# A change to a kernel

A Trainium2 kernel in Tile. Each change is traced through the code before it is run; then its result is given, and at the end why.

## The reference

~~~python
import numpy as np
import jax
import jax.numpy as jnp
def _softmax(x, axis=-1):
    return jax.nn.softmax(x, axis=axis)
def _gelu(x):
    return jax.nn.gelu(x, approximate=True)
def _silu(x):
    return jax.nn.silu(x)
def _sigmoid(x):
    return jax.nn.sigmoid(x)
def _layernorm(x, axis=-1, eps=1e-05):
    m = jnp.mean(x, axis=axis, keepdims=True)
    v = jnp.var(x, axis=axis, keepdims=True)
    return (x - m) / jnp.sqrt(v + eps)
def _scatter_add(tgt, idx, src, axis=0):
    return tgt.at[idx].add(src)
def _segment_sum(src, seg, n):
    return jax.ops.segment_sum(src, seg, n)
kernel_name = 'mk_gnn_resnorm_d2_gnn_r16_177302'
def setup_inputs(seed: int=0):
    np.random.seed(seed)
    _w = jnp.asarray
    def _rec_inputs():
        import jax
        import jax.numpy as jnp
        _gk = jax.random.key(seed)
        x = -0.0001126 + 1 * jax.random.normal(jax.random.fold_in(_gk, 1), (6250, 256), jnp.float32)
        src = jax.random.randint(jax.random.fold_in(_gk, 2), (100000,), 0, 6250, jnp.int32)
        dst = jax.random.randint(jax.random.fold_in(_gk, 3), (100000,), 0, 6250, jnp.int32)
        _o = jnp.argsort(dst, stable=True)
        src = src[_o]
        dst = dst[_o]
        return (x, src, dst)
    x, src, dst = _rec_inputs()
    def _L0_gnn_setup():
        import jax, jax.numpy as jnp
        import numpy as np
        H, C = (4, 64)
        NEG_SLOPE = 0.2
        def _gatv2_layer(x, src, dst, n, Wl, Wr, att, b):
            xl = (x @ Wl).reshape(n, H, C)
            xr = (x @ Wr).reshape(n, H, C)
            e = jax.nn.leaky_relu(xl[src] + xr[dst], NEG_SLOPE)
            logits = jnp.einsum('ehc,hc->eh', e, att)
            m = jax.ops.segment_max(logits, dst, num_segments=n)
            ex = jnp.exp(logits - m[dst])
            denom = jax.ops.segment_sum(ex, dst, num_segments=n)
            alpha = ex / (denom[dst] + 1e-16)
            msg = xl[src] * alpha[:, :, None]
            out = jax.ops.segment_sum(msg, dst, num_segments=n)
            return out.reshape(n, H * C) + b
        key = jax.random.key(seed)
        ks = jax.random.split(key, 10)
        N, E, F = (1875, 30000, 256)
        x = jax.random.normal(ks[0], (N, F), dtype=jnp.float32)
        edge_index = jax.random.randint(ks[1], (2, E), 0, N, dtype=jnp.int64)
        s = 1.0 / np.sqrt(F)
        def w(k, shape):
            return jax.random.uniform(k, shape, jnp.float32, -s, s)
        return {'x': x, 'edge_index': edge_index, 'Wl1': w(ks[2], (F, H * C)), 'Wr1': w(ks[3], (F, H * C)), 'att1': w(ks[4], (H, C)), 'b1': jnp.zeros((H * C,), jnp.float32), 'Wl2': w(ks[5], (F, H * C)), 'Wr2': w(ks[6], (F, H * C)), 'att2': w(ks[7], (H, C)), 'b2': jnp.zeros((H * C,), jnp.float32)}
    _L0_gnn_all = _L0_gnn_setup()
    _L0_gnn_in = {k: v for k, v in _L0_gnn_all.items() if k in ('Wl1', 'Wr1', 'att1', 'b1', 'Wl2', 'Wr2', 'att2', 'b2')}
    del _L0_gnn_all
    def _L1_gnn_setup():
        import jax, jax.numpy as jnp
        import numpy as np
        ALPHA = 0.2
        N_NODES, N_EDGES, N_FEAT, N_HID, N_HEADS = (3125, 50000, 256, 32, 8)
        key = jax.random.key(seed)
        k_h, k_w, k_a, k_s, k_d = jax.random.split(key, 5)
        h = jax.random.normal(k_h, (N_NODES, N_FEAT), dtype=jnp.float32)
        W = jax.random.normal(k_w, (N_HEADS, N_FEAT, N_HID), dtype=jnp.float32) * 0.05
        a = jax.random.normal(k_a, (N_HEADS, 2 * N_HID), dtype=jnp.float32) * 0.05
        src = jax.random.randint(k_s, (N_EDGES,), 0, N_NODES, dtype=jnp.int32)
        dst = jax.random.randint(k_d, (N_EDGES,), 0, N_NODES, dtype=jnp.int32)
        return {'h': h, 'W': W, 'a': a, 'src': src, 'dst': dst}
    _L1_gnn_all = _L1_gnn_setup()
    _L1_gnn_in = {k: v for k, v in _L1_gnn_all.items() if k in ('W', 'a')}
    del _L1_gnn_all
    return {'x': x, 'src': src, 'dst': dst, 'L0_gnn_Wl1': _L0_gnn_in['Wl1'], 'L0_gnn_Wr1': _L0_gnn_in['Wr1'], 'L0_gnn_att1': _L0_gnn_in['att1'], 'L0_gnn_b1': _L0_gnn_in['b1'], 'L0_gnn_Wl2': _L0_gnn_in['Wl2'], 'L0_gnn_Wr2': _L0_gnn_in['Wr2'], 'L0_gnn_att2': _L0_gnn_in['att2'], 'L0_gnn_b2': _L0_gnn_in['b2'], 'L1_gnn_W': _L1_gnn_in['W'], 'L1_gnn_a': _L1_gnn_in['a']}
def reference(x, src, dst, L0_gnn_Wl1, L0_gnn_Wr1, L0_gnn_att1, L0_gnn_b1, L0_gnn_Wl2, L0_gnn_Wr2, L0_gnn_att2, L0_gnn_b2, L1_gnn_W, L1_gnn_a):
    import jax
    import jax.numpy as jnp
    def _L0_gnn_ref(x, edge_index, Wl1, Wr1, att1, b1, Wl2, Wr2, att2, b2):
        import jax, jax.numpy as jnp
        import numpy as np
        H, C = (4, 64)
        NEG_SLOPE = 0.2
        def _gatv2_layer(x, src, dst, n, Wl, Wr, att, b):
            xl = (x @ Wl).reshape(n, H, C)
            xr = (x @ Wr).reshape(n, H, C)
            e = jax.nn.leaky_relu(xl[src] + xr[dst], NEG_SLOPE)
            logits = jnp.einsum('ehc,hc->eh', e, att)
            m = jax.ops.segment_max(logits, dst, num_segments=n)
            ex = jnp.exp(logits - m[dst])
            denom = jax.ops.segment_sum(ex, dst, num_segments=n)
            alpha = ex / (denom[dst] + 1e-16)
            msg = xl[src] * alpha[:, :, None]
            out = jax.ops.segment_sum(msg, dst, num_segments=n)
            return out.reshape(n, H * C) + b
        n = x.shape[0]
        loops = jnp.arange(n, dtype=edge_index.dtype)
        src = jnp.concatenate([edge_index[0], loops])
        dst = jnp.concatenate([edge_index[1], loops])
        h = _gatv2_layer(x, src, dst, n, Wl1, Wr1, att1, b1)
        h = jax.nn.elu(h)
        h = _gatv2_layer(h, src, dst, n, Wl2, Wr2, att2, b2)
        return h
    def _L1_gnn_ref(h, W, a, src, dst):
        import jax, jax.numpy as jnp
        import numpy as np
        ALPHA = 0.2
        N_NODES, N_EDGES, N_FEAT, N_HID, N_HEADS = (3125, 50000, 256, 32, 8)
        N = h.shape[0]
        H, _, D = W.shape
        Wh = jnp.einsum('nf,hfd->hnd', h, W)
        a1, a2 = (a[:, :D], a[:, D:])
        s1 = jnp.einsum('hnd,hd->hn', Wh, a1)
        s2 = jnp.einsum('hnd,hd->hn', Wh, a2)
        e = jax.nn.leaky_relu(s1[:, src] + s2[:, dst], ALPHA)
        seg_max = jax.vmap(lambda x: jax.ops.segment_max(x, dst, num_segments=N))(e)
        ex = jnp.exp(e - seg_max[:, dst])
        denom = jax.vmap(lambda x: jax.ops.segment_sum(x, dst, num_segments=N))(ex)
        attn = ex / denom[:, dst]
        msg = attn[:, :, None] * Wh[:, src]
        out = jax.vmap(lambda m: jax.ops.segment_sum(m, dst, num_segments=N))(msg)
        return jnp.transpose(out, (1, 0, 2)).reshape(N, H * D)
    edge_index = jnp.stack([src, dst])
    x = _layernorm(x + _L0_gnn_ref(x, edge_index, L0_gnn_Wl1, L0_gnn_Wr1, L0_gnn_att1, L0_gnn_b1, L0_gnn_Wl2, L0_gnn_Wr2, L0_gnn_att2, L0_gnn_b2), axis=-1)
    x = _layernorm(x + _L1_gnn_ref(x, L1_gnn_W, L1_gnn_a, src, dst), axis=-1)
    return x
_drawn_inputs = setup_inputs
def setup_inputs(seed=0):
    import zlib
    import numpy as np
    out = dict(_drawn_inputs(seed))
    spreads = {'L0_gnn_b1': (0.0, 0.1), 'L0_gnn_b2': (0.0, 0.1)}
    factors = {'L0_gnn_Wr1': 36.158, 'L0_gnn_att1': 8.0, 'L0_gnn_Wr2': 64.0, 'L0_gnn_att2': 64.0}
    for name, (base, spread) in spreads.items():
        noise = np.random.default_rng([zlib.crc32(name.encode()), seed]).standard_normal(out[name].shape)
        drawn = base * np.exp(spread * noise) if base else spread * noise
        out[name] = jnp.asarray(drawn.astype(out[name].dtype))
    for name, factor in factors.items():
        out[name] = (out[name] * factor).astype(out[name].dtype)
    return out
~~~

## The kernel

This version passes the check below. Parts that the changes do not touch are left out, as marked.

~~~python
import math
from contextlib import ExitStack
import concourse.bass as bass
import concourse.tile as tile
from concourse import mybir
from concourse._compat import with_exitstack
# ... lines 7 to 12 stand in the diff
AX = mybir.AxisListType
PSUM = bass.MemoryType.PSUM
DRAM = bass.MemoryType.DRAM
P = 128
BIG = 1.5e38
SLOPE = 0.2
EPS = 1e-5
FAR = 1 << 20
RUNS = 64
EARLY = (14, 12, 11)
LATE = 4
def columns(E, N, NB):
# ... lines 25 to 35 left out
    for b in range(NB):
        most = P * b
        cols.append(next(
            c for c in range(199) if (over[c] + 3.5 * sd[c] <= most if b else over[c] < 0.01)
        ))
    low = max((c for c in range(199) if N - over[c] <= P // 4), default=0)
    high = next(c for c in range(199) if over[c] <= P // 4)
    pmf += [0.0] * 200
    held = next(
# ... lines 45 to 48 left out
    assert cols[1] <= held < cols[0]
    return cols, low, high, held
@with_exitstack
def tile_general_path(
# ... lines 53 to 60 left out
    b1: bass.AP,
# ... lines 62 to 68 left out
):
    nc = tc.nc
    N, F = x.shape
    E = src.shape[0]
    H2, D2 = att1.shape
    H1, _, D1 = w3.shape
    NB = -(-N // P)
    NP = NB * P
    assert F == 2 * P and N < NP
    T = 8
    KE = -(-E // (P * T)) * T
# ... lines 80 to 84 left out
    consts = ctx.enter_context(tc.tile_pool(name="consts", bufs=1))
    pairs_d = dram.tile([EP, 2], I32, name="pairs_d")
    last_d = dram.tile([NP, 1], I32, name="last_d")
# ... lines 88 to 98 left out
    nc.gpsimd.iota(diff, pattern=[[1, P]], base=0, channel_multiplier=-1,
                   allow_small_or_imprecise_dtypes=True)
# ... lines 101 to 103 left out
    nc.vector.tensor_scalar(above, diff, 0.0, None, op0=OP.is_gt)
    pos1 = consts.tile([P, 1], F32, name="pos1")
    nc.gpsimd.iota(pos1, pattern=[[0, 1]], base=1, channel_multiplier=1,
                   allow_small_or_imprecise_dtypes=True)
# ... lines 108 to 118 left out
    for i, (wl, wr) in enumerate(((wl1, wr1), (wl2, wr2))):
# ... lines 120 to 129 left out
    att = [spread(f"att{i}", a, [[1, F]]) for i, a in enumerate((att1, att2))]
    bias = [spread(f"bias{i}", b, [[1, F]]) for i, b in enumerate((b1, b2))]
    a_src = spread("a_src", a3[:, :D1], [[2 * D1, H1], [1, D1]])
    a_dst = spread("a_dst", a3[:, D1:], [[2 * D1, H1], [1, D1]])
    last_i = consts.tile([P, NB], I32, name="last_i")
    src_s = consts.tile([P, KE], I32, name="src_s")
    dst_s = consts.tile([P, KE], I32, name="dst_s")
# ... lines 137 to 166 left out
    with ExitStack() as es:
        one = es.enter_context(tc.tile_pool(name="sort_one", bufs=1))
        work = es.enter_context(tc.tile_pool(name="sort_work", bufs=2))
        dense = es.enter_context(tc.tile_pool(name="dense0", bufs=2))
        ps = es.enter_context(tc.tile_pool(name="sort_ps", bufs=1, space=PSUM))
# ... lines 172 to 174 left out
        for name, ap, pad in (("src_e", src, 0), ("dst_e", dst, N)):
            t = one.tile([P, KE], I32, name=name)
# ... lines 177 to 187 left out
        pairs = one.tile([P, KE, 2], I32, name="pairs")
# ... lines 189 to 192 left out
        part_i = one.tile([P, KE], I32, name="part_i")
# ... lines 194 to 196 left out
        part_h = one.tile([P, KE], I32, name="part_h")
        nc.vector.tensor_single_scalar(part_h, dst_e, 7, op=OP.logical_shift_right)
# ... lines 199 to 201 left out
        nc.gpsimd.iota(steps, pattern=[[1, P]], base=0, channel_multiplier=0,
                       allow_small_or_imprecise_dtypes=True)
        ones = one.tile([P, P], F32, name="ones")
        nc.vector.memset(ones, 1.0)
        def one_hots(g):
            s = slice(g * T, (g + 1) * T)
            oh_lo = work.tile([P, T, P], BF16, name="oh_lo")
            nc.vector.tensor_tensor(
                oh_lo, steps[:, None, :].to_broadcast([P, T, P]),
                lo[:, s].unsqueeze(2).to_broadcast([P, T, P]), op=OP.is_equal,
            )
            oh_hi = work.tile([P, T, NB], BF16, name="oh_hi")
            nc.vector.tensor_tensor(
                oh_hi, steps[:, None, :NB].to_broadcast([P, T, NB]),
                hi[:, s].unsqueeze(2).to_broadcast([P, T, NB]), op=OP.is_equal,
            )
            return oh_lo, oh_hi
        ph = ps.tile([P, NB], F32, name="ph")
        for g in range(NG):
            oh_lo, oh_hi = one_hots(g)
            for t in range(T):
                nc.tensor.matmul(ph, oh_lo[:, t, :], oh_hi[:, t, :],
                                 start=g == 0 and t == 0, stop=g == NG - 1 and t == T - 1)
        count = one.tile([P, NB], F32, name="count")
        nc.vector.tensor_copy(count, ph)
        pc = ps.tile([P, 2, NB], F32, name="ph")
        nc.tensor.matmul(pc[:, 0, :], ones, count, start=True, stop=True)
        nc.tensor.matmul(pc[:, 1, :], above, count, start=True, stop=True)
# ... lines 230 to 232 left out
        nc.vector.tensor_tensor_scan(upto, ones[:, :NB], block, 0.0, op0=OP.mult, op1=OP.add)
# ... lines 234 to 238 left out
        nc.vector.scalar_tensor_tensor(last, start[:, 0, :], -1.0, count, op0=OP.add, op1=OP.add)
        none = one.tile([P, NB], F32, name="none")
        nc.vector.tensor_scalar(none, count, 0.0, float(FAR), op0=OP.is_equal, op1=OP.mult)
# ... lines 242 to 245 left out
        last_t = one.tile([NB, P], I32, name="last_t")
# ... lines 247 to 249 left out
        for g in range(NG):
            s = slice(g * T, (g + 1) * T)
            oh_lo, oh_hi = one_hots(g)
            pa = ps.tile([P, T, P], BF16, name="pa")
            pn = ps.tile([P, T, NB], F32, name="pn")
            for t in range(T):
                nc.tensor.transpose(pa[:, t, :], oh_lo[:, t, :], identb)
                nc.tensor.matmul(pn[:, t, :], oh_lo[:, t, :], oh_hi[:, t, :], start=True, stop=True)
# ... lines 258 to 260 left out
            for t in range(T):
                to = start[:, t + 1, :] if t + 1 < T else after[:, 0, :]
                nc.vector.tensor_add(to, start[:, t, :], pn[:, t, :])
# ... lines 264 to 268 left out
            nc.vector.tensor_mul(picked, px, oh_hi)
            base = work.tile([P, T], F32, name="base")
            nc.vector.reduce_sum(base, picked, axis=AX.X)
            for t0 in range(0, T, 4):
# ... lines 273 to 276 left out
                for t in range(4):
                    c = g * T + t0 + t
                    equal = work.tile([P, P], F32, name="equal")
                    nc.vector.scalar_tensor_tensor(
                        equal, pk[:, t, :], key[:, c : c + 1], below,
                        op0=OP.is_equal, op1=OP.mult, accum_out=within[:, c : c + 1],
                    )
            place = work.tile([P, T], I32, name="place", bufs=4)
# ... lines 285 to 300 left out
        one = es.enter_context(tc.tile_pool(name="runs", bufs=1))
        ps = es.enter_context(tc.tile_pool(name="runs_ps", bufs=1, space=PSUM))
# ... lines 303 to 332 left out
        nc.vector.tensor_scalar(tail_node, t1, over, float(FAR), op0=OP.mult, op1=OP.add)
# ... lines 334 to 341 left out
        nc.vector.tensor_scalar(tail_to, t2, is_last, float(FAR), op0=OP.mult, op1=OP.add)
    def per_head(t, H, D):
        return t.rearrange("p (h d) -> p h d", h=H)
    def edge_phase(tag, H, D, tab_d, tab_w, other_d, other_w, acc_d, logits):
        W = H * (D + 1)
        S = T + 1
        with ExitStack() as es:
# ... lines 349 to 361 left out
            for g in range(NG):
# ... lines 363 to 399 left out
                for t in range(T):
                    c = g * T + t
                    nc.vector.scalar_tensor_tensor(
                        acc[:, t, :W], prev if t == 0 else acc[:, t - 1, :W], goes[:, c : c + 1],
                        msg[:, t, :], op0=OP.mult, op1=OP.add,
# ... lines 405 to 410 left out
            part = one.tile([P, W + H], F32, name="part")
            nc.vector.tensor_copy(part, acc[:, T - 1, :])
# ... lines 413 to 420 left out
            for h0 in range(0, H, 4):
                pt = ps.tile([P, 4, P], F32, name="pt")
                for h in range(4):
                    nc.tensor.transpose(
                        pt[:, h, :], part[:, W + h0 + h : W + h0 + h + 1].to_broadcast([P, P]), ident
# ... lines 426 to 434 left out
            nc.vector.tensor_sub(scales[:, 0, :], part[:, W:], whole[:, W:])
            nc.vector.tensor_sub(scales[:, 1, :], end[:, W:], whole[:, W:])
            nc.scalar.activation(scales, scales, AF.Exp)
            for i, t in enumerate((part, end)):
# ... lines 439 to 443 left out
            nc.tensor.matmul(pw, same, part[:, :W], start=True, stop=True)
# ... lines 445 to 460 left out
    def leaky(o, i):
        nc.vector.scalar_tensor_tensor(o, i, SLOPE, i, op0=OP.mult, op1=OP.max)
    def logits2(layer):
        def f(work, src_rows, dst_rows, to):
# ... lines 465 to 470 left out
            nc.vector.reduce_sum(to, z4, axis=AX.X)
        return f
    def logits1(work, src_rows, dst_rows, to):
        e = work.tile([P, T, H1], F32, name="e")
        nc.vector.tensor_add(e, src_rows[:, :, W1:], dst_rows)
        leaky(to, e)
    def gatv2_out(layer, work, i):
# ... lines 478 to 499 left out
        nc.vector.tensor_scalar(den, per_head(xl, H2, D2)[:, :, D2], 1e-16, None, op0=OP.add)
# ... lines 501 to 507 left out
    def layer_norm(work, o, t):
# ... lines 509 to 513 left out
        nc.vector.tensor_scalar(sd, mv[:, 1:2], EPS, None, op0=OP.add)
        nc.scalar.activation(sd, sd, AF.Sqrt)
        nc.vector.reciprocal(sd, sd)
        nc.vector.tensor_scalar(o, t, mv[:, 0:1], sd, op0=OP.subtract, op1=OP.mult)
    edge_phase("a", H2, D2, xl_d[0], W2, xr_d[0], F, acc2_d, logits2(0))
    with ExitStack() as es:
        work = es.enter_context(tc.tile_pool(name="node1", bufs=3))
        ps = es.enter_context(tc.tile_pool(name="node1_ps", bufs=2, space=PSUM))
        for i in range(NB):
# ... lines 523 to 527 left out
            nc.vector.scalar_tensor_tensor(h, neg, -1.0, h, op0=OP.add, op1=OP.add)
            tables2(1, work, ps, h, i)
    edge_phase("b", H2, D2, xl_d[1], W2, xr_d[1], F, acc2_d, logits2(1))
    with ExitStack() as es:
        work = es.enter_context(tc.tile_pool(name="node2", bufs=3))
        ps = es.enter_context(tc.tile_pool(name="node2_ps", bufs=2, space=PSUM))
        for i in range(NB):
# ... lines 535 to 544 left out
            for a, to in ((a_src, row[:, W1:]), (a_dst, s2)):
                prod = work.tile([P, F], F32, name="prod")
                nc.vector.tensor_mul(prod, pm[:, :F], a)
                nc.vector.reduce_sum(to, prod.rearrange("p (h d) -> p h d", h=H1), axis=AX.X)
# ... lines 549 to 569 left out
def kernel_body(
# ... lines 571 to 578 left out
    b1: bass.AP,
# ... lines 580 to 586 left out
):
    nc = tc.nc
    N, F = x.shape
    E = src.shape[0]
    NB = -(-N // P)
    NP = NB * P
    cols, low, high, held = columns(E, N, NB)
    CM = max(cols)
# ... lines 595 to 598 left out
    plan = ctx.enter_context(tc.tile_pool(name="plan", bufs=1))
    node_i = plan.tile([P, NB], I32, name="node_i")
    fits = plan.tile([P, 1], I32, name="fits")
    done = plan.tile([P, 1], I32, name="done")
# ... lines 603 to 610 left out
    near_d = dram.tile([NP, CM + F], F32, name="near_d")
    with tc.manual_schedule():
        make_plan(
            tc, x, src, dst, ((wl1, wr1, att1), (wl2, wr2, att2)), (b1, b2), w3, a3,
            cols, low, high, held, node_i, fits, ident, eps, nobody, att, wc, wh, fixed, xl1_d, near_d,
# ... lines 616 to 620 left out
    with tc.If(ok != 0):
        with tc.manual_schedule():
            tile_by_degree(
                tc, x, att1, b1, b2, w3, a3, out, [held] + cols[1:], node_i, near_d, ident, eps, nobody,
# ... lines 625 to 627 left out
    with tc.If(right == 0):
        tile_general_path(
            tc, x, src, dst, wl1, wr1, att1, b1, wl2, wr2, att2, b2, w3, a3, out,
        )
@with_exitstack
def make_plan(
    ctx, tc, x, src, dst, layers, biases, w3, a3, cols, low, high, held, node_i, fits, ident, eps, nobody,
    att, wc, wh, fixed, xl1_d, near_d,
):
    nc = tc.nc
    N, F = x.shape
    E = src.shape[0]
    NB = node_i.shape[1]
    NP = NB * P
    H2, D2 = att[0].shape[1], att[0].shape[2] - 1
# ... lines 643 to 650 stand in the diff
    assert (NP + 1) << SHIFT < 1 << 24 and NB % PART == 0
    by, down = next(
        (m, d) for d in range(24, 8, -1) for m in (-(-(1 << d) // NB),)
        if (NP - 1) * m < 1 << 24 and all(n * m >> d == n // NB for n in range(NP))
    )
    assert NP * by >> down >= P
    SEGS, STEP, BITS = 17, 3, 6
    LEAD = 1 << BITS - 1
    MEAN = E // N
    LONG = MEAN * (STEP - 1) + CM + 2 * LEAD - 1
    WIDE = CM + LEAD - 1
    assert (SEGS - 1) * STEP < NB <= SEGS * STEP
    one = ctx.enter_context(tc.tile_pool(name="plan_one", bufs=1))
# ... lines 664 to 667 left out
    hot = ctx.enter_context(tc.tile_pool(name="plan_hot", bufs=2))
    ps = ctx.enter_context(tc.tile_pool(name="plan_ps", bufs=1, space=PSUM))
    pst = ctx.enter_context(tc.tile_pool(name="table1_ps", bufs=2, space=PSUM))
    dram = ctx.enter_context(tc.tile_pool(name="list_dram", bufs=1, space=DRAM))
    list_d = dram.tile([-(-(LEAD + E) // LONG) * LONG + LONG], I32, name="list_d")
    def iota(name, shape, pattern, base=0, mult=0, dtype=F32):
        t = one.tile(shape, dtype, name=name)
        nc.gpsimd.iota(t, pattern=pattern, base=base, channel_multiplier=mult,
                       allow_small_or_imprecise_dtypes=True)
        return t
    def filled_tile(name, shape, value, dtype=F32):
        t = one.tile(shape, dtype, name=name)
# ... lines 680 to 693 left out
    def left(i, engine):
# ... lines 695 to 703 left out
        for c, prod in enumerate(prods):
# ... lines 705 to 709 left out
    def right(i):
# ... lines 711 to 713 left out
        nc.vector.tensor_scalar(att[i][:, :, :D2], raw3, 1.0 - SLOPE, None, op0=OP.mult)
        nc.vector.memset(wc[i][:, 1, :, :, D2:], 0.0)
        for c in range(2):
            wt3 = wts[1][:, c, :].rearrange("p (h d) -> p h d", h=H2)
            nc.vector.tensor_scalar(wc[i][:, 1, c, :, :D2], wt3, -1.0, None, op0=OP.mult)
# ... lines 719 to 721 left out
    assert P - 32 <= whole < P and NB - odd > PART
    assert whole == P - 1
# ... lines 724 to 726 left out
    group_of = {b: (j, b - b0, b1 - b0) for j, (b0, b1) in enumerate(groups) for b in range(b0, b1)}
    def load_x():
        for b0 in range(0, full_x, PART):
            nc.sync.dma_start(
                x_all[:, b0 : b0 + PART, :],
                bass.AP(tensor=x.tensor, offset=x.offset + b0 * F,
                        ap=[[NB * F, P], [F, PART], [1, F]]),
            )
        for b0 in range(full_x, NB, PART):
            for p0, p1 in ((0, whole // 16 * 16), (whole // 16 * 16, whole)):
                nc.sync.dma_start(
                    x_all[p0:p1, b0 : b0 + PART, :],
                    x[p0 * NB : p1 * NB, :].rearrange("(p b) f -> p b f", b=NB)[:, b0 : b0 + PART, :],
                )
            if b0 < odd:
                nc.sync.dma_start(
                    x_all[whole : whole + 1, b0:odd, :],
                    x[whole * NB + b0 : whole * NB + odd, :].unsqueeze(0),
# ... lines 745 to 748 left out
    def of_nodes(t, b0, b1):
        return t.rearrange("(p b) w -> p b w", b=NB)[:, b0:b1, :]
    kept = [0]
    def keep_x():
        b0, b1 = kept[0] * PART, (kept[0] + 1) * PART
        kept[0] += 1
        nc.sync.dma_start(of_nodes(near_d, b0, b1)[:, :, CM:], x_all[:, b0:b1, :])
# ... lines 756 to 762 left out
    def put_rows(j):
        b0, b1 = groups[j]
        rows = made.pop(j)[:, : b1 - b0, :]
        nc.scalar.copy(rows[:, :, W2], placed[0][:, b0:b1])
        nc.sync.dma_start(of_nodes(xl1_d[:NP], b0, b1), rows)
# ... lines 768 to 781 left out
    def tables(n):
        for i in range(at[0], min(NB, at[0] + n)):
            if i == 0:
                turn(0)
            if i + 1 < NB:
                turn(i + 1)
            table(i)
        at[0] = min(NB, at[0] + n)
    dst_e = one.tile([P, KE], I32, name="dst_e")
    next_e = one.tile([P, 1], I32, name="next_e")
# ... lines 792 to 805 left out
    load(0, "a")
    nc.scalar.preload_act_table_set("natural_log_exp_and_others")
    load_x()
    for _ in range(4):
        keep_x()
    make_identity(nc, ident)
    spot = iota("spot", [P, KE], [[1, KE]], base=1)
# ... lines 813 to 819 stand in the diff
    nc.scalar.dma_start(list_d[LEAD + E :].unsqueeze(0), nothing)
    nc.scalar.dma_start(
        list_d[LEAD : LEAD + E].rearrange("(a b) -> a b", a=a), src.rearrange("(a b) -> a b", a=a)
    )
    far = filled_tile("far", [P, CM], NP, I32)
    ranks = iota("ranks", [P, CM], [[1, CM]])
    usual = iota("usual", [P, SEGS * STEP], [[0, SEGS], [MEAN, STEP]], base=-LEAD)
    ones = filled_tile("ones_f", [P, P], 1.0)
    ones_b = filled_tile("ones_b", [P, P], 1.0, BF16)
    ones_k = filled_tile("ones_k", [P, 512], 1.0)
    steps = iota("steps_k", [P, KEYS, NB], [[1, KEYS], [0, NB]], dtype=BF16)
    nc.gpsimd.memset(eps, EPS)
    nc.gpsimd.memset(nobody, 0.0)
    nc.gpsimd.memset(nobody[:, 0, :W2].rearrange("p (h d) -> p h d", h=H2)[:, :, D2:], -BIG)
# ... lines 834 to 842 stand in the diff
        if b == NB or cols[b] != cols[b0]:
            nc.gpsimd.memset(most[:, b0:b], float(cols[b0]))
            b0 = b
    first = one.tile([P, KE], F32, name="first")
    nc.vector.memset(first[:, :1], 1.0)
    HALF = KE // 2
    HR = RUNS // 2
    edge = one.tile([P, 2, HR + 1], F32, name="edge")
    for h in range(2):
        nc.vector.memset(edge[:, h, :1], float(KE - h * HALF))
    above = one.tile([P, P], F32, name="above_f")
    nc.vector.tensor_scalar(above, diff, 0.0, None, op0=OP.is_gt)
    less = one.tile([P, P], BF16, name="less_b")
    nc.vector.tensor_scalar(less, diff, 0.0, -1.0, op0=OP.is_le, op1=OP.mult)
# ... lines 857 to 861 left out
    nc.vector.scalar_tensor_tensor(
        runs, dst_e, float(1 << SHIFT), spot, op0=OP.mult, op1=OP.add
    )
    nc.vector.tensor_mul(runs, runs, first)
    ends = one.tile([P, RUNS], F32, name="ends")
    for h, part_runs in enumerate((runs[:, HALF:], runs[:, :HALF])):
# ... lines 868 to 871 left out
    tables(8)
# ... lines 873 to 875 left out
    for k, b in enumerate(biases):
# ... lines 877 to 879 left out
    run_i = one.tile([P, RUNS], I32, name="run_i")
    nc.vector.tensor_scalar(run_i, ends, -1.0, None, op0=OP.add)
    part = one.tile([P, 3, RUNS], I32, name="part")
    nc.vector.tensor_single_scalar(part[:, 1, :], run_i, SHIFT, op=OP.logical_shift_right)
    nc.vector.tensor_single_scalar(part[:, 0, :], part[:, 1, :], float(by), op=OP.mult)
    nc.vector.tensor_single_scalar(part[:, 0, :], part[:, 0, :], down, op=OP.logical_shift_right)
    nc.vector.scalar_tensor_tensor(
# ... lines 887 to 910 stand in the diff
                             start=g == 0 and t == 0, stop=g == RUNS // T - 1 and t == T - 1)
        if g + 1 < RUNS // T:
            tables(1)
    count = one.tile([P, NB], F32, name="count")
    nc.vector.tensor_copy(count, ph)
    total = one.tile([P, 1], F32, name="total")
    nc.vector.reduce_sum(total, count, axis=AX.X)
# ... lines 918 to 921 left out
    nc.vector.tensor_tensor_scan(upto, ones_k[:, :NB], count, 0.0, op0=OP.mult, op1=OP.add)
# ... lines 923 to 925 left out
    nc.vector.tensor_sub(flat[:, :NB], upto, count)
    base = one.tile([P, 2], F32, name="base")
    nc.vector.tensor_copy(base, pc)
    begin_f = one.tile([P, SEGS], F32, name="begin_f")
    nc.vector.tensor_scalar(begin_f, within[:, :, 0], base[:, 1:], None, op0=OP.add)
    begin_i = one.tile([P, SEGS], I32, name="begin_i")
    nc.vector.tensor_scalar(begin_i, begin_f, float(E), 0.0, op0=OP.min, op1=OP.max)
    piece_of = one.tile([P, SEGS, LONG], I32, name="piece_of")
# ... lines 934 to 940 left out
    nc.vector.tensor_scalar(key, count, float(high), float(low), op0=OP.min, op1=OP.max)
    nc.vector.tensor_scalar(key, key, -1.0, float(high), op0=OP.mult, op1=OP.add)
    oh = one.tile([P, KEYS, NB], BF16, name="oh")
    nc.vector.tensor_tensor(
        oh, steps, key[:, None, :].to_broadcast([P, KEYS, NB]), op=OP.is_equal
    )
    tables(1)
# ... lines 948 to 951 left out
    for c0, c1 in cuts:
        if c0 == 2 * 512:
            tables(1)
        pk = ps.tile([P, 512], F32, name="pk", bufs=2)
        nc.tensor.matmul(pk[:, : c1 - c0], ones_b, ohf[:, c0:c1], start=True, stop=True)
        nc.vector.tensor_tensor_scan(
            cum[:, c0:c1], ones_k[:, : c1 - c0], pk[:, : c1 - c0],
            cum[:, c0 - 1 : c0] if c0 else 0.0, op0=OP.mult, op1=OP.add,
        )
    tables(1)
    for c0, c1 in cuts:
        if c0 == 2 * 512:
            tables(1)
        pk = ps.tile([P, 512], F32, name="pk", bufs=2)
        nc.tensor.matmul(pk[:, : c1 - c0], less, ohf[:, c0:c1], start=True, stop=True)
        nc.vector.tensor_add(cum[:, c0:c1], cum[:, c0:c1], pk[:, : c1 - c0])
    tables(6)
    nc.vector.tensor_mul(cum, cum, ohf)
    place_f = keep.tile([P, NB], F32, name="place_f")
    nc.vector.reduce_sum(place_f, cum.rearrange("p (k b) -> p b k", k=KEYS), axis=AX.X)
    place = one.tile([P, NB], I32, name="place_i")
    nc.vector.tensor_copy(place, place_f)
# ... lines 974 to 982 stand in the diff
    )
    nc.sync.dma_start(xl1_d[NP:], nobody[:, 0, : W2 + 1])
    placed.append(place_f)
    for j in sorted(made):
        if groups[j][1] <= at[0]:
            put_rows(j)
    wrong = one.tile([P, KE + 2 * NB + 1], F32, name="wrong")
    off = one.tile([P, SEGS, STEP], F32, name="off")
    off_i = one.tile([P, SEGS, STEP], I32, name="off_i")
    bit = one.tile([P, BITS, SEGS, STEP], I32, name="bit")
    def numbers_of_moves():
        nc.vector.tensor_sub(off, within, usual.rearrange("p (s j) -> p s j", s=SEGS))
        nc.vector.tensor_sub(off, off, within[:, :, :1].to_broadcast([P, SEGS, STEP]))
        nc.vector.tensor_scalar(off_i, off, 0.0, float(2 * LEAD - 1), op0=OP.max, op1=OP.min)
        for k in range(BITS):
            nc.vector.tensor_scalar(
                bit[:, k], off_i, k, 1, op0=OP.logical_shift_right, op1=OP.bitwise_and
            )
    def order_of_edges():
        last_of = wrong[:, KE + NB : KE + 2 * NB]
        nc.vector.tensor_tensor(wrong[:, : KE - 1], dst_e[:, : KE - 1], dst_e[:, 1:], op=OP.is_gt)
        nc.vector.tensor_tensor(wrong[:, KE - 1 : KE], dst_e[:, KE - 1 :], next_e, op=OP.is_gt)
        nc.vector.tensor_tensor(
            last_of, off.rearrange("p s j -> p (s j)")[:, :NB],
            off_i.rearrange("p s j -> p (s j)")[:, :NB], op=OP.not_equal,
        )
        nc.vector.tensor_mul(last_of, last_of, count)
# ... lines 1010 to 1041 stand in the diff
    for k in range(STEP):
        for first_at in (0, LEAD):
            data = piece_of[:, :, MEAN * k + first_at : MEAN * k + first_at + WIDE]
            if first_at == 0:
                nc.vector.tensor_copy(moved[:, :, k, :], data)
            else:
                nc.vector.copy_predicated(
                    moved[:, :, k, :],
                    bit[:, BITS - 1, :, k : k + 1].to_broadcast([P, SEGS, WIDE]), data,
                )
    tables(17)
    every = moved.rearrange("p s j w -> p (s j) w")
    bits = bit.rearrange("p b s j -> p b (s j)")
    for k in range(BITS - 2, -1, -1):
        n = CM + (1 << k) - 1
        nc.vector.copy_predicated(
# ... lines 1058 to 1073 stand in the diff
    near = every[:, :NB, :CM]
    no = one.tile([P, NB, CM], I32, name="no")
    spans = [(k, min(NB, k + 9)) for k in range(0, NB, 9)]
    def lacking(k0, k1):
        shape = [P, k1 - k0, CM]
        nc.vector.tensor_tensor(
            no[:, k0:k1, :], ranks[:, None, :].to_broadcast(shape),
            count[:, k0:k1].unsqueeze(2).to_broadcast(shape), op=OP.is_ge,
        )
    def fill(k0, k1):
        shape = [P, k1 - k0, CM]
# ... lines 1085 to 1087 left out
        nc.gpsimd.dma_start(
            near_d.rearrange("(p k) c -> p k c", k=NB)[:, k0:k1, :CM].bitcast(I32),
# ... lines 1090 to 1095 left out
    nc.vector.tensor_scalar(many, pb[:, 1:], float(P), None, op0=OP.is_gt)
    nc.vector.tensor_add(many, many, pb[:, :1])
    nc.vector.tensor_scalar(fits, many, 0.0, None, op0=OP.is_equal)
    tables(NB)
# ... lines 1100 to 1102 left out
def tile_by_degree(
    ctx, tc, x, att1, b1, b2, w3, a3, out, cols, node_i, near_d, ident, eps, nobody,
    xl1_d, att, wc, wh, fixed, done,
):
    nc = tc.nc
    N, F = x.shape
    H2, D2 = att1.shape
    H1, _, D1 = w3.shape
    NB = -(-N // P)
    NP = NB * P
    T = 9
    A1 = F + H1
    W2 = H2 * (D2 + 1)
    CM = near_d.shape[1] - F
    FEW = CM - cols[0]
    dram = ctx.enter_context(tc.tile_pool(name="deg_dram", bufs=1, space=DRAM))
    consts = ctx.enter_context(tc.tile_pool(name="deg_consts", bufs=1))
# ... lines 1120 to 1124 left out
    near = consts.tile([P, NB, CM + F], F32, name="near_r")
    sources = near[:, :, :CM].bitcast(I32)
    x1 = near[:, :, CM:]
# ... lines 1128 to 1130 left out
    assert (NP + 1) << KEY < 1 << 24
    CK = -(-max(cols) // 8) * 8
    numbers = consts.tile([P, P], F32, name="numbers")
    nc.gpsimd.iota(numbers, pattern=[[1, P]], base=0, channel_multiplier=0,
                   allow_small_or_imprecise_dtypes=True)
    number = numbers[:, :CK]
    mine = consts.tile([P, 1], F32, name="own_number")
    nc.gpsimd.iota(mine, pattern=[[0, 1]], base=0, channel_multiplier=1,
                   allow_small_or_imprecise_dtypes=True)
    node_of = consts.tile([P, P], F32, name="node_of")
    edges_of = consts.tile([P, P], F32, name="edges_of")
    hot = consts.tile([P, FEW], F32, name="few_hot")
    lack = consts.tile([P, FEW], F32, name="few_lack")
    few_at = consts.tile([P, 2], I32, name="few_at")
    few_row = consts.tile([P, max(W2 + 1, A1)], F32, name="few_row")
    soon = consts.tile([P, len(EARLY), max(EARLY)], I32, name="soon")
# ... lines 1147 to 1160 left out
    for k, h in enumerate((a3[:, :D1], a3[:, D1:])):
# ... lines 1162 to 1167 left out
    def last_weights():
        prod = consts.tile([P, F], F32, name="wh_prod")
        for c in range(2):
            for j, a in enumerate((a_src, a_dst)):
# ... lines 1172 to 1176 left out
    def node(b):
        return bass.IndirectOffsetOnAxis(ap=node_i[:, b : b + 1], axis=0)
# ... lines 1179 to 1187 left out
    def find_few(work, ps):
        got = work.tile([P, 1 + FEW], F32, name="few_got", bufs=1)
        nc.vector.tensor_copy(got[:, 1:], sources[:, 0, cols[0] :])
        nc.vector.tensor_single_scalar(lack, got[:, 1:], float(NP), op=OP.is_lt)
        n = work.tile([P, 2], F32, name="few_n", bufs=1)
        nc.vector.reduce_sum(n[:, :1], lack, axis=AX.X)
        nc.vector.tensor_scalar(lack, lack, -1.0, BIG, op0=OP.add, op1=OP.mult)
        nc.vector.tensor_scalar(edges_of, numbers, mine, None, op0=OP.is_gt)
        po = ps.tile([P, 1], F32, name="few_o", tag="tp")
        nc.tensor.matmul(po, edges_of, n[:, :1], start=True, stop=True)
        nc.vector.tensor_copy(got[:, :1], po)
        nc.vector.tensor_add(n[:, 1:], n[:, :1], got[:, :1])
        nc.vector.tensor_scalar(node_of, numbers, got[:, :1], None, op0=OP.is_ge)
        nc.vector.scalar_tensor_tensor(
            node_of, numbers, n[:, 1:], node_of, op0=OP.is_lt, op1=OP.mult
        )
        pk = ps.tile([P, 1 + FEW], F32, name="few_k", tag="tp")
        nc.tensor.matmul(pk, node_of, got, start=True, stop=True)
        which = work.tile([P, 1], F32, name="few_which", bufs=1)
        nc.vector.tensor_sub(which, mine, pk[:, :1])
        nc.vector.tensor_scalar(hot, numbers[:, :FEW], which, None, op0=OP.is_equal)
        at_k = work.tile([P, FEW], F32, name="few_at_k", bufs=1)
        nc.vector.tensor_mul(at_k, hot, pk[:, 1:])
# ... lines 1211 to 1220 left out
    def few_logits(work, ps, lg, few, H):
        each = work.tile([P, FEW, H], F32, name="few_each", bufs=1)
        nc.vector.tensor_mul(
            each, few.unsqueeze(1).to_broadcast([P, FEW, H]),
            hot.unsqueeze(2).to_broadcast([P, FEW, H]),
        )
        pf = ps.tile([P, FEW, H], F32, name="few_lg", tag="tp")
        nc.tensor.matmul(
            pf.rearrange("p k h -> p (k h)"), edges_of, each.rearrange("p k h -> p (k h)"),
            start=True, stop=True,
        )
        nc.vector.tensor_add(
            lg[:, cols[0] : cols[0] + FEW, :] if lg.shape[1] == CM else lg[:, cols[0] + 1 :, :],
            pf, lack.unsqueeze(2).to_broadcast([P, FEW, H]),
        )
    def few_sum(work, ps, wt, S, H, width):
# ... lines 1237 to 1243 left out
        each = work.tile([P, FEW, H], F32, name="few_weight", bufs=1)
        nc.vector.tensor_mul(each, pw, hot.unsqueeze(2).to_broadcast([P, FEW, H]))
        weight = work.tile([P, H], F32, name="few_wt", bufs=1)
        nc.vector.reduce_sum(weight, each.rearrange("p k h -> p h k"), axis=AX.X)
        part = work.tile([P, F], F32, name="few_part", bufs=1)
        nc.vector.tensor_mul(
            per_head(part, H), per_head(few_row[:, : H * width], H)[:, :, : F // H],
            weight.unsqueeze(2).to_broadcast([P, H, F // H]),
        )
        return part
# ... lines 1254 to 1256 left out
    def begin(own, table, width):
        for b, n in enumerate(EARLY):
            begun[b] = row_tiles(b, own)
            gather_rows(b, *begun[b], own, table[:AHEAD], soon, width, 0, n)
    def sort_sources(work, ps, b):
        n = cols[b]
        keys = work.tile([P, CK], F32, name="keys")
        nc.vector.memset(keys, -float(NP << KEY))
        nc.vector.tensor_single_scalar(
            keys[:, :n], spots[:, b, :n], -float(1 << KEY), op=OP.mult
# ... lines 1267 to 1273 left out
        places = work.tile([P, CK], I32, name="places")
        nc.vector.tensor_single_scalar(places, order, -1.0, op=OP.mult)
        nc.vector.tensor_single_scalar(spots[:, b, :n], places[:, :n], KEY, op=OP.logical_shift_right)
        e = EARLY[b]
        nc.vector.tensor_single_scalar(soon[:, b, :e], spots[:, b, :e], AHEAD - 1, op=OP.min)
        nc.vector.tensor_single_scalar(
            late[:, b : b + 1], spots[:, b, e - 1 : e], float(AHEAD), op=OP.is_ge
        )
        if b + 1 == len(EARLY):
            pb = ps.tile([P, b + 1], F32, name="pb", tag="tp")
            nc.tensor.matmul(pb, ones, late, start=True, stop=True)
            bad = work.tile([P, 1], F32, name="bad")
            nc.vector.reduce_sum(bad, pb, axis=AX.X)
            nc.vector.tensor_single_scalar(done, bad, 0.0, op=OP.is_equal)
# ... lines 1288 to 1303 left out
    def weights(work, ps, lg, S, H, wt=None, scalar=0, last=None):
# ... lines 1305 to 1333 left out
    def weighted_sum(work, ps, rows, cut, wts, H, width, between, plus, more=False):
# ... lines 1335 to 1337 left out
        for k, t in enumerate(plus):
# ... lines 1339 to 1357 left out
    def added_up(work, prod, rows, cut, wts, H, width, between):
        wt, _ = wts
        acc = work.tile([P, F], F32, name="acc_v", bufs=2)
        base = 0
        for k, (g, (s0, s1)) in enumerate(zip(rows, cut)):
# ... lines 1363 to 1370 left out
            if k + 1 == len(cut) or cut[k + 1][1] - base > prod.shape[1]:
                part = acc if base == 0 else work.tile([P, F], F32, name="part_v", bufs=1)
# ... lines 1373 to 1377 left out
                base = s1
# ... lines 1379 to 1535 left out
    def finish1(work, pst, b, acc):
# ... lines 1537 to 1542 left out
        def rest():
# ... lines 1544 to 1552 left out
            def tables(hT):
                made = []
                for j in range(2):
                    made.append(pst.tile([P, W2], F32, name="pm", tag="tp"))
                    product(made[j], hT, wc[1][:, j])
                return lambda: [put(j, to, made[j]) for j, to in enumerate((xl2_d, xr2_d))]
# ... lines 1559 to 1571 left out
    def finish2(work, pst, b, h):
        mv, sd = spread_of(work, h)
        def rest():
            layer_norm(x1[:, b, :], h, mv, sd)
            def tables(hT):
                pm = pst.tile([P, F + 2 * H1], F32, name="pm3", tag="tp")
                product(pm, hT, wh)
                def put():
                    row = work.tile([P, A1], F32, name="row3")
                    nc.scalar.copy(row, pm[:, :A1])
                    nc.scalar.copy(s2[:, b, :], pm[:, A1:])
                    nc.sync.dma_start(wh_d[b * P : (b + 1) * P], row)
                return put
# ... lines 1585 to 1597 left out
        ps = es.enter_context(tc.tile_pool(name="ps3", bufs=3, space=PSUM))
# ... lines 1599 to 1695 left out
~~~

## The check

Each version is built for the chip and then run in the instruction-level simulator with its race detector on. The run must end, and the outputs must be finite and agree with the reference within bounds. A version can fail by a data race, a semaphore race, a deadlock, NaN or inf, wrong values, a read of memory that it has not written, or a refusal by the build. The simulator fills memory that was never written with NaN and refuses most reads of bytes that still belong to an earlier tile. Tile gives a tile its slot at its first write; tiles of one tag take their slots in the order in which the code first writes them, while other ready work may be reordered; a deadlock over slots is found when the kernel is built. The race detector takes semaphore waits and drains, with what follows from them, as order. Queue order serves between TensorE's matmuls and transposes, except in the row-tile case below; on another engine it does not order a compute instruction's write after an earlier compute instruction's read, whatever the distance. It also counts as data races, when nothing orders them, two engines on one PSUM bank and 32-partition quadrant, reads included; two matmuls from different row tiles of one tiling mode into one bank and quadrant; and two Pool instructions in which different Q7 cores both read or both write the same 16 partitions, the cores being counted from each operand's start partition. A wait on an engine's compute instruction covers its earlier compute instructions. Most reads of SBUF or PSUM bytes last written under another tensor's name are refused, padding included.

## Change 1, to the kernel above

~~~diff
--- before.py
+++ after.py
@@ -7,6 +7,7 @@
 from concourse.masks import make_identity
 F32 = mybir.dt.float32
 BF16 = mybir.dt.bfloat16
+F16 = mybir.dt.float16
 I32 = mybir.dt.int32
 AF = mybir.ActivationFunctionType
 OP = mybir.AluOpType
@@ -643,8 +644,16 @@
     H1, _, D1 = w3.shape
     W2 = H2 * (D2 + 1)
     CM = max(cols)
-    T = 16
+    T, TP = 16, 18
     KE = -(-E // (P * T)) * T
+    VAL = CM + 2
+    val_by, val_down = next(
+        (m, d) for d in range(6, 20) for m in (-(-(1 << d) // VAL),)
+        if all(n * m >> d == n // VAL for n in range(NB * VAL))
+    )
+    assert NB * VAL <= 1 << 11 and NB * VAL * val_by < 1 << 24
+    cut_p = [(0, TP)] + [(b, min(NB, b + T)) for b in range(TP, NB, T)]
+    NBP = TP + -(-(NB - TP) // T) * T
     PART = 7
     SHIFT = KE.bit_length()
     KEYS = high - low + 1
@@ -813,7 +822,7 @@
     diff = iota("diff_f", [P, P], [[1, P]], mult=-1)
     nothing = filled_tile("nothing", [1, list_d.shape[0] - E - LEAD], 0, I32)
     nc.gpsimd.memset(next_e, NP)
-    each = iota("each", [P, P, T], [[1, P], [0, T]], dtype=BF16)
+    each = iota("each", [P, P, TP], [[1, P], [0, TP]], dtype=F16)
     left(0, nc.gpsimd)
     a = next(d for d in range(512, 0, -16) if E % d == 0)
     nc.scalar.dma_start(list_d[:LEAD].unsqueeze(0), nothing[:, :LEAD])
@@ -834,9 +843,11 @@
     nc.gpsimd.memset(nobody[:, 0, W2 : W2 + 1], float(NP))
     nc.gpsimd.memset(nobody[:, 1, F : F + H1], -BIG)
     part_of = iota("part_of", [P, 1], [[0, 1]], mult=1)
-    vals = one.tile([P, 2, NB], BF16, name="vals")
-    nc.gpsimd.iota(vals[:, 0, :], pattern=[[1, NB]], base=0, channel_multiplier=0,
-                   allow_small_or_imprecise_dtypes=True)
+    blocks_of = iota("blocks_of", [P, NB], [[VAL, NB]])
+    vals = one.tile([P, NBP], F16, name="vals")
+    to = one.tile([P, 2, NBP], F16, name="to")
+    nc.gpsimd.memset(vals, 0.0)
+    nc.gpsimd.memset(to, 255.0)
     most = one.tile([P, NB], F32, name="most")
     b0 = 0
     for b in range(1, NB + 1):
@@ -887,24 +898,24 @@
         part[:, 1, :], part[:, 0, :], -float(NB), part[:, 1, :], op0=OP.mult, op1=OP.add
     )
     nc.vector.tensor_single_scalar(part[:, 2, :], run_i, (1 << SHIFT) - 1, op=OP.bitwise_and)
-    lohi = one.tile([P, 2, RUNS], BF16, name="lohi")
+    lohi = one.tile([P, 2, RUNS], F16, name="lohi")
     nc.vector.tensor_copy(lohi, part[:, :2, :])
     nc.vector.tensor_copy(edge[:, :, 1:], part[:, 2, :].rearrange("p (h r) -> p h r", h=2))
-    size = one.tile([P, RUNS], BF16, name="size")
+    size = one.tile([P, RUNS], F16, name="size")
     nc.vector.tensor_sub(
         size.rearrange("p (h r) -> p h r", h=2), edge[:, :, :HR], edge[:, :, 1:]
     )
     ph = ps.tile([P, NB], F32, name="ph", tag="ph")
     for g in range(RUNS // T):
         s = slice(g * T, (g + 1) * T)
-        oh_hi = hot.tile([P, NB, T], BF16, name="oh_hi")
+        oh_hi = hot.tile([P, NB, TP], F16, name="oh_hi")[:, :, :T]
         nc.vector.tensor_tensor(
-            oh_hi, each[:, :NB, :], lohi[:, 1:2, s].to_broadcast([P, NB, T]), op=OP.is_equal
+            oh_hi, each[:, :NB, :T], lohi[:, 1:2, s].to_broadcast([P, NB, T]), op=OP.is_equal
         )
         nc.vector.tensor_mul(oh_hi, oh_hi, size[:, None, s].to_broadcast([P, NB, T]))
-        oh_lo = hot.tile([P, P, T], BF16, name="oh_lo")
+        oh_lo = hot.tile([P, P, TP], F16, name="oh_lo")[:, :, :T]
         nc.vector.tensor_tensor(
-            oh_lo, each, lohi[:, 0:1, s].to_broadcast([P, P, T]), op=OP.is_equal
+            oh_lo, each[:, :, :T], lohi[:, 0:1, s].to_broadcast([P, P, T]), op=OP.is_equal
         )
         for t in range(T):
             nc.tensor.matmul(ph, oh_lo[:, :, t], oh_hi[:, :, t],
@@ -974,9 +985,10 @@
     piece = one.tile([P, 2, NB], I32, name="piece")
     nc.vector.tensor_single_scalar(piece[:, 0, :], place, P - 1, op=OP.bitwise_and)
     nc.vector.tensor_single_scalar(piece[:, 1, :], place, 7, op=OP.logical_shift_right)
-    nc.vector.tensor_scalar(vals[:, 1, :], count, 255.0, None, op0=OP.min)
-    to = one.tile([P, 2, NB], BF16, name="to")
-    nc.vector.tensor_copy(to, piece)
+    nc.vector.scalar_tensor_tensor(
+        vals[:, :NB], count, float(VAL - 1), blocks_of, op0=OP.min, op1=OP.add
+    )
+    nc.vector.tensor_copy(to[:, :, :NB], piece)
     nc.sync.dma_start(
         next_e[:last],
         bass.AP(tensor=dst.tensor, offset=dst.offset + KE, ap=[[KE, last], [1, 1]]),
@@ -1010,32 +1022,29 @@
         nc.vector.tensor_scalar(
             wrong[:, KE + 2 * NB :], base[:, :1], float(E), None, op0=OP.not_equal
         )
-    pp = ps.tile([P, 3, NB], F32, name="pp")
-    for b0 in range(0, NB, T):
-        n = min(T, NB - b0)
+    pp = ps.tile([P, 2, NB], F32, name="pp")
+    for g, (b0, b1) in enumerate(cut_p):
+        n = TP if g == 0 else T
         s = slice(b0, b0 + n)
-        oh_hi = hot.tile([P, NB, T], BF16, name="oh_hi")[:, :, :n]
+        oh_hi = hot.tile([P, NB, TP], F16, name="oh_hi")[:, :, :n]
         nc.vector.tensor_tensor(
             oh_hi, each[:, :NB, :n], to[:, 1:2, s].to_broadcast([P, NB, n]), op=OP.is_equal
         )
-        given = hot.tile([P, 3, NB, T], BF16, name="given")[:, :, :, :n]
+        given = hot.tile([P, 2, NB, TP], F16, name="given")[:, :, :, :n]
         nc.vector.tensor_scalar(given[:, 0], oh_hi, part_of, None, op0=OP.mult)
-        for j in range(2):
-            nc.vector.tensor_mul(
-                given[:, 1 + j], oh_hi, vals[:, j : j + 1, s].to_broadcast([P, NB, n])
-            )
-        oh_lo = hot.tile([P, P, T], BF16, name="oh_lo")[:, :, :n]
+        nc.vector.tensor_mul(given[:, 1], oh_hi, vals[:, None, s].to_broadcast([P, NB, n]))
+        oh_lo = hot.tile([P, P, TP], F16, name="oh_lo")[:, :, :n]
         nc.vector.tensor_tensor(
             oh_lo, each[:, :, :n], to[:, 0:1, s].to_broadcast([P, P, n]), op=OP.is_equal
         )
-        for t in range(n):
-            b = b0 + t
+        for b in range(b0, b1):
+            t = b - b0
             nc.tensor.matmul(pp, oh_lo[:, :, t], given[:, :, :, t], start=b == 0, stop=b == NB - 1)
-        if b0 + n < NB:
-            tables(2)
-        if b0 == T:
+        if b1 < NB:
+            tables(3)
+        if g == 0:
             numbers_of_moves()
-        if b0 == 2 * T:
+        if g == 1:
             order_of_edges()
             left(1, nc.gpsimd)
     moved = one.tile([P, SEGS, STEP, WIDE], I32, name="moved")
@@ -1058,16 +1067,26 @@
             every[:, :, :n], bits[:, k, :].unsqueeze(2).to_broadcast([P, SEGS * STEP, n]),
             every[:, :, 1 << k : (1 << k) + n],
         )
-    got = one.tile([P, 3, NB], F32, name="got")
+    got = one.tile([P, 2, NB], F32, name="got")
     nc.vector.tensor_copy(got, pp)
+    got_i = one.tile([P, 2, NB], I32, name="got_i")
+    nc.vector.tensor_copy(got_i[:, 0, :], got[:, 1, :])
+    nc.vector.tensor_single_scalar(got_i[:, 1, :], got_i[:, 0, :], float(val_by), op=OP.mult)
+    nc.vector.tensor_single_scalar(
+        got_i[:, 1, :], got_i[:, 1, :], val_down, op=OP.logical_shift_right
+    )
     nc.vector.scalar_tensor_tensor(
-        node_i, got[:, 0, :], float(NB), got[:, 1, :], op0=OP.mult, op1=OP.add
+        node_i, got[:, 0, :], float(NB), got_i[:, 1, :], op0=OP.mult, op1=OP.add
     )
-    nc.vector.tensor_tensor(wrong[:, KE : KE + NB], got[:, 2, :], most, op=OP.is_gt)
+    counts = one.tile([P, NB], F32, name="counts")
+    nc.vector.scalar_tensor_tensor(
+        counts, got_i[:, 1, :], -float(VAL), got[:, 1, :], op0=OP.mult, op1=OP.add
+    )
+    nc.vector.tensor_tensor(wrong[:, KE : KE + NB], counts, most, op=OP.is_gt)
     bad = one.tile([P, 2], F32, name="bad")
     nc.vector.reduce_sum(bad[:, :1], wrong, axis=AX.X)
     nc.vector.tensor_scalar(
-        bad[:, 1:], got[:, 2, :1], -float(held), 0.0, op0=OP.add, op1=OP.max
+        bad[:, 1:], counts[:, :1], -float(held), 0.0, op0=OP.add, op1=OP.max
     )
     pb = ps.tile([P, 2], F32, name="pb", tag="ph")
     nc.tensor.matmul(pb, ones, bad, start=True, stop=True)
~~~

### Trace

1. The diff, hunk by hunk.
   - F16 is defined.
   - `T, TP = 16, 18`, `VAL`, `val_by`/`val_down`, `cut_p` and `NBP` are new.
   - `each` becomes fp16 `[P, P, 18]`.
   - `vals` becomes fp16 `[P, NBP]`. `to` moves up as fp16 `[P, 2, NBP]`. Both are preset by Pool, and `blocks_of` is new.
   - `lohi`, `size`, `oh_hi` and `oh_lo` become fp16, and the first loop uses `[:T]` views.
   - `vals` packs block and count in one number, and `to[:, :, :NB]` is filled from `piece`.
   - The `pp` loop goes from four groups to three, with PSUM `pp` at `[P, 2, NB]` and `given` with two planes.
   - The decode goes through `got_i` and `counts`.

2. Sizes. N = 6250 gives NB = 49 and NP = 6272. E = 100000 gives KE = ceil(100000/2048)·16 = 784, so SHIFT = 10. `cut_p` is (0,18), (18,34), (34,49). NBP = 18 + 2·16 = 50. The last slice is 34:50, inside 50. Its column 49 holds 0 in `vals` and 255 in `to`, written by the two `nc.gpsimd.memset` lines under the same names. No unwritten byte is read.

3. Does the packing fit fp16? The body of `columns` is partly left out. `over[c] < 0.01` for a Poisson degree of mean 16 over 6250 nodes gives CM near 38: the tail above 37 is about 2.1e-6, and above 38 about 0.8e-6, against a limit of 1.6e-6. VAL is then 40 and 49·40 = 1960 ≤ 2048, so every packed integer up to 1959 is exact in fp16. CM = 39 would give 2009, which also holds. The assert passes.

4. Does `next` find a divisor? For VAL = 40, d = 13 gives m = 205 with error 1959·0.2/8192 = 0.048 > 1/40, which fails. d = 16 gives m = 1639 with error 1959·0.6/65536 = 0.018 < 0.025, which holds. The product 1960·1639 is 3.2M, below 2^24, so the fp32 multiply on the int32 tensor is exact and the shift is right.

5. Matmul exactness. `given[:, 0]` is at most 127 and `given[:, 1]` at most 1959. `oh_lo` is 0 or 1, both operands are fp16, and accumulation is fp32. One node hits each slot, so `got` is exact. `counts` = packed − 40·block is exact. The clamp at VAL − 1 = CM + 1 still exceeds every `most`, so the overflow tests keep their meaning.

6. The accumulation group of `pp`: `start=b == 0` and `stop=b == NB - 1` over b = 0..48, each once, with t = b − b0 at most 17 in group 0 and 14 in the last. 98 fp32 columns fit one bank. The padded column never enters a matmul.

7. Interleaved calls. Formerly `tables(2)` ran after three groups, 6 in total. Now `tables(3)` runs after two groups, again 6. `numbers_of_moves()` runs in group 0 before `order_of_edges()` in group 1, so `off` and `off_i` are written before `last_of` reads them. `bit` is written before `moved` uses it. That order is kept.

8. Space. `each` grows by 512 B. `oh_lo` grows by 2·512 and `oh_hi` by 2·196. `given` goes from 4704 to 3528 B twice, which is −2352. The small tiles add under 1 KiB. The net is near zero. Engines: Pool touches SBUF only, and `scalar_tensor_tensor` takes SBUF operands.

9. The narrowed range. fp16 holds finite values only to 65504, where bf16 holds fp32's range. Which values enter `lohi`? `nc.vector.tensor_copy(lohi, part[:, :2, :])` copies every run slot, unused ones included. `part` comes from `run_i = ends - 1`. A half row has 392 edges at about 16 per node, so about 25 runs fill 32 slots, and the rest of `ends` are leftovers. The extraction lines 868 to 871 are left out. `runs` was multiplied by `first`, so its non-first entries are 0, and the largest 32 of a half must include such zeros unless those lines replace them.

10. Follow one zero. `run_i` = −1. The logical shift by 10 gives `part[:, 1]` = 4194303. With `by` = 2675 and `down` = 17 (6271·2675 = 16774925 < 2^24), the product 1.12e10 exceeds int32. If it clamps, the shift by 17 gives 16383; if it becomes the minimum, 16384. Then `part[:, 1]` = 4194303 − 49·16383 = 3391536, or 3391487. Were the shift arithmetic, −1·2675 shifted logically by 17 is 32767, and the block number is about −1.6M. Each case is far beyond 65504.

11. Does a printed line clamp it? None stands between `run_i` and `lohi`. The bf16 copy gave a finite number that matched no block. The fp16 copy has no finite code for it and rounds to infinity. The Trainium skill does not say whether this conversion saturates.

12. Would the infinity alter numbers? `is_equal` against `each` yields 0. `size` is finite: its terms are at most 784 and 1023. The histogram stays right, so the outputs would be right if nothing checks intermediates. The check does count an infinity on the way, and this one sits in a tile that a Vector instruction writes and the next ones read. `BIG = 1.5e38`, whose double is still finite, fits a kernel written to keep intermediates finite.

13. `size` in fp16 is exact to 784. The pads have dst 6272, giving lo = 128 and hi = 0, both finite. `to` at 255 matches neither index range.

14. Weighing. Packing, padding, space, order and decode all close. The remaining fault is the unused run slots overflowing in `tensor_copy(lohi, part[:, :2, :])`, on every schedule and in the first histogram phase. It rests on leftovers being zeros and on fp16 conversion giving infinity. The forecast is an infinity on the way, with a pass as the alternative if the conversion saturates or the value goes unchecked.

Verdict before the run: it produces NaN or inf (chance of passing: 42 in 100).

### Result

The version produced NaN or inf.

~~~text
NonfiniteError: lohi_343 has 588 nonfinite elements, 0.5859375%
~~~

## Trying a fix

Steps 9 to 11 found it. `lohi_343` is read broadcast over 128·49·16 = 100352 elements; 588 = 49·12, likely 12 leftover slots in one 16-slot group. Bounding the copy repairs it; bounding `run_i` at zero would count false edges for node 0.

~~~diff
--- before.py
+++ after.py
@@ -900,5 +900,5 @@
     nc.vector.tensor_single_scalar(part[:, 2, :], run_i, (1 << SHIFT) - 1, op=OP.bitwise_and)
     lohi = one.tile([P, 2, RUNS], F16, name="lohi")
-    nc.vector.tensor_copy(lohi, part[:, :2, :])
+    nc.vector.tensor_scalar(lohi, part[:, :2, :], 255.0, -1.0, op0=OP.min, op1=OP.max)
     nc.vector.tensor_copy(edge[:, :, 1:], part[:, 2, :].rearrange("p (h r) -> p h r", h=2))
     size = one.tile([P, RUNS], F16, name="size")
~~~

Real block numbers 0 to 48 and partition numbers 0 to 127, and the pad's 128, pass the bounds unchanged and are exact in fp16. A leftover's block becomes 255 or -1, which matches no block, so its odd `size` still counts nowhere. No tile or byte is added. The remaining risk is a second fault in the packed `vals` path or the three-group loop, which the run had not reached; the trace's arithmetic for both closes. Chance of passing: 86 in 100.

The patched version passed the check.

The run confirms the cause: with the copy bounded, the version passes, so the check finds no second fault behind it; the patched version was not run on a chip.

The patch cures the overflow at its source, adds no order and gives up no part of the change. The output bounds alone are no separate proof of the packed `vals` path. That the 12 slots are leftovers is a guess at the left-out extraction lines, marked as likely.

## Why change 1 failed

The deciding rules are fp16's largest finite value, 65504, and the check's demand for finite values, which reaches a tile between two Vector instructions. Before the change these slots were safe because bf16 has fp32's range.

On a chip, infinity or a saturated 65504 would equal nothing in `each`, so `is_equal` still gives 0 and the histogram stands; only the checker objects (not run).

The trace in hindsight. The forecast was right. Steps 9 to 11 decided it: unused slots, their value after the shifts, and no clamp before `lohi`. Recounted: `by` 2675 and `down` 17, 6271·2675 = 16774925, 4194303 − 49·16383 = 3391536, and VAL 40 with 1960 packed codes all hold as arithmetic; the last two start from a leftover of zero and a CM of 38, which no printed line shows.

The result settles step 11's doubt, since the conversion does not saturate in the simulator, and step 12's doubt whether an intermediate value is checked. Step 9 rested on the left-out extraction lines; the result supports it but does not show which value a leftover holds. Step 13's pad value of 6272 and step 3's estimate of CM also rested on left-out lines. Step 12's remark on `BIG` was a guess. The packing, padding and decode that other steps closed stand unchanged in the patched version, which passed.

To carry over. When a tile moves from bf16 to fp16, work out what its unused or sentinel slots hold after every shift and multiply, and check each against 65504, even if a later comparison discards them.
